# Readiness tracking for the transposed adjacency limits in the attention layer's background scheduling

A Trainium2 kernel in Tile, reviewed for correctness before it was run.

## The reference

~~~python
import numpy as np
import jax
import jax.numpy as jnp
def _softmax(x, axis=-1):
    return jax.nn.softmax(x, axis=axis)
def _gelu(x):
    return jax.nn.gelu(x, approximate=True)
def _silu(x):
    return jax.nn.silu(x)
def _sigmoid(x):
    return jax.nn.sigmoid(x)
def _layernorm(x, axis=-1, eps=1e-5):
    m = jnp.mean(x, axis=axis, keepdims=True)
    v = jnp.var(x, axis=axis, keepdims=True)
    return (x - m) / jnp.sqrt(v + eps)
def _scatter_add(tgt, idx, src, axis=0):
    return tgt.at[idx].add(src)
def _segment_sum(src, seg, n):
    return jax.ops.segment_sum(src, seg, n)
kernel_name = 'mk_adj_preln_d2_adj_256_83421f'
def setup_inputs(seed: int = 0):
    np.random.seed(seed)
    _w = jnp.asarray
    def _rec_inputs():
        import jax
        import jax.numpy as jnp
        _gk = jax.random.key(seed)
        x = -0.0005207 + 1.001 * jax.random.normal(jax.random.fold_in(_gk, 1), (8, 2048, 256), jnp.float32)
        _a = jax.random.bernoulli(jax.random.fold_in(_gk, 2), 0.015625, (2048, 2048))
        _a = jnp.logical_or(_a, jnp.swapaxes(_a, -1, -2))
        _a = jnp.logical_or(_a, jnp.eye(2048, dtype=bool))
        adj = _a.astype(jnp.int32)
        return x, adj
    x, adj = _rec_inputs()
    def _L0_gnn_setup():
        import jax, jax.numpy as jnp
        import numpy as np
        import math
        CHUNK = 256
        NUM_HEADS = 4
        EPS = 1e-05
        key = jax.random.key(seed)
        ks = jax.random.split(key, 12)
        B, N, F = (4, 2048, 256)
        x = jax.random.normal(ks[0], (B, N, F), dtype=jnp.float32)
        adj_matrix = jax.random.randint(ks[1], (N, N), 0, 2, dtype=jnp.int32)
        s = 1.0 / math.sqrt(F)
        Wq = jax.random.normal(ks[2], (F, F), dtype=jnp.float32) * s
        bq = jnp.zeros((F,), dtype=jnp.float32)
        Wk = jax.random.normal(ks[3], (F, F), dtype=jnp.float32) * s
        bk = jnp.zeros((F,), dtype=jnp.float32)
        Wv = jax.random.normal(ks[4], (F, F), dtype=jnp.float32) * s
        bv = jnp.zeros((F,), dtype=jnp.float32)
        Wo = jax.random.normal(ks[5], (F, F), dtype=jnp.float32) * s
        bo = jnp.zeros((F,), dtype=jnp.float32)
        gamma = jnp.ones((F,), dtype=jnp.float32)
        beta = jnp.zeros((F,), dtype=jnp.float32)
        return {'x': x, 'adj_matrix': adj_matrix, 'Wq': Wq, 'bq': bq, 'Wk': Wk, 'bk': bk, 'Wv': Wv, 'bv': bv, 'Wo': Wo, 'bo': bo, 'gamma': gamma, 'beta': beta}
    _L0_gnn_all = _L0_gnn_setup()
    _L0_gnn_in = {k: v for k, v in _L0_gnn_all.items() if k in ('Wq', 'bq', 'Wk', 'bk', 'Wv', 'bv', 'Wo', 'bo', 'gamma', 'beta', )}
    del _L0_gnn_all
    def _L1_gnn_setup():
        import jax, jax.numpy as jnp
        import numpy as np
        IN_DIM = 256
        OUT_DIM = 64
        NUM_HEADS = 4
        ALPHA = 0.2
        NEG_INF = -9000000000000000.0
        key = jax.random.key(seed)
        k1, k2, k3, k4 = jax.random.split(key, 4)
        B, N = (4, 2048)
        h = jax.random.normal(k1, (B, N, IN_DIM), dtype=jnp.float32)
        adj = jax.random.randint(k2, (N, N), 0, 2, dtype=jnp.int32)
        W = jax.random.normal(k3, (IN_DIM, NUM_HEADS * OUT_DIM), dtype=jnp.float32) * (1.0 / np.sqrt(IN_DIM))
        a = jax.random.normal(k4, (2 * OUT_DIM,), dtype=jnp.float32) * (1.0 / np.sqrt(2 * OUT_DIM))
        return {'h': h, 'adj': adj, 'W': W, 'a': a}
    _L1_gnn_all = _L1_gnn_setup()
    _L1_gnn_in = {k: v for k, v in _L1_gnn_all.items() if k in ('W', 'a', )}
    del _L1_gnn_all
    return {
        "x": x,
        "adj": adj,
        "L0_gnn_Wq": _L0_gnn_in["Wq"],
        "L0_gnn_bq": _L0_gnn_in["bq"],
        "L0_gnn_Wk": _L0_gnn_in["Wk"],
        "L0_gnn_bk": _L0_gnn_in["bk"],
        "L0_gnn_Wv": _L0_gnn_in["Wv"],
        "L0_gnn_bv": _L0_gnn_in["bv"],
        "L0_gnn_Wo": _L0_gnn_in["Wo"],
        "L0_gnn_bo": _L0_gnn_in["bo"],
        "L0_gnn_gamma": _L0_gnn_in["gamma"],
        "L0_gnn_beta": _L0_gnn_in["beta"],
        "L1_gnn_W": _L1_gnn_in["W"],
        "L1_gnn_a": _L1_gnn_in["a"],
    }
def reference(x, adj, L0_gnn_Wq, L0_gnn_bq, L0_gnn_Wk, L0_gnn_bk, L0_gnn_Wv, L0_gnn_bv, L0_gnn_Wo, L0_gnn_bo, L0_gnn_gamma, L0_gnn_beta, L1_gnn_W, L1_gnn_a):
    import jax
    import jax.numpy as jnp
    def _L0_gnn_ref(x, adj_matrix, Wq, bq, Wk, bk, Wv, bv, Wo, bo, gamma, beta):
        import jax, jax.numpy as jnp
        import numpy as np
        import math
        CHUNK = 256
        NUM_HEADS = 4
        EPS = 1e-05
        B, N, Fin = x.shape
        H = NUM_HEADS
        Dout = Wq.shape[0]
        Dh = Dout // H
        Nc = N // CHUNK
        q = (x @ Wq.T + bq).reshape(B, N, H, Dh).transpose(0, 2, 1, 3)
        k = (x @ Wk.T + bk).reshape(B, N, H, Dh).transpose(0, 2, 1, 3)
        v = (x @ Wv.T + bv).reshape(B, N, H, Dh).transpose(0, 2, 1, 3)
        kc = k.reshape(B, H, Nc, CHUNK, Dh)
        vc = v.reshape(B, H, Nc, CHUNK, Dh)
        scores = jnp.einsum('bhnd,bhjcd->bhnjc', q, kc) / jnp.sqrt(jnp.asarray(Dh, dtype=q.dtype))
        scores = jnp.clip(scores, -10.0, 10.0)
        mask = adj_matrix.reshape(N, Nc, CHUNK)[None, None]
        scores = jnp.where(mask == 0, jnp.asarray(-10.0, scores.dtype), scores)
        attn = jax.nn.softmax(scores, axis=-1)
        ctx = jnp.einsum('bhnjc,bhjcd->bhnd', attn, vc)
        ctx = ctx.transpose(0, 2, 1, 3).reshape(B, N, Dout)
        out = ctx @ Wo.T + bo
        out = out + x
        mu = jnp.mean(out, axis=-1, keepdims=True)
        var = jnp.mean(jnp.square(out - mu), axis=-1, keepdims=True)
        out = (out - mu) * jax.lax.rsqrt(var + EPS) * gamma + beta
        return out
    def _L1_gnn_ref(h, adj, W, a):
        import jax, jax.numpy as jnp
        import numpy as np
        IN_DIM = 256
        OUT_DIM = 64
        NUM_HEADS = 4
        ALPHA = 0.2
        NEG_INF = -9000000000000000.0
        B, N, _ = h.shape
        H, D = (NUM_HEADS, OUT_DIM)
        q = (h @ W).reshape(B, N, H, D)
        a_src, a_dst = (a[:D], a[D:])
        e_src = jnp.einsum('bnhd,d->bnh', q, a_src)
        e_dst = jnp.einsum('bnhd,d->bnh', q, a_dst)
        e = e_src[:, :, None, :] + e_dst[:, None, :, :]
        e = jnp.where(e >= 0, e, ALPHA * e)
        mask = (adj > 0)[None, :, :, None]
        e = jnp.where(mask, e, NEG_INF)
        attn = jax.nn.softmax(e, axis=2)
        h_prime = jnp.einsum('bijh,bjhd->bihd', attn, q)
        return jax.nn.elu(h_prime.reshape(B, N, H * D))
    h = jnp.maximum(_layernorm(x, axis=-1), 0.0)
    x = x + _L0_gnn_ref(h, adj, L0_gnn_Wq, L0_gnn_bq, L0_gnn_Wk, L0_gnn_bk, L0_gnn_Wv, L0_gnn_bv, L0_gnn_Wo, L0_gnn_bo, L0_gnn_gamma, L0_gnn_beta)
    h = jnp.maximum(_layernorm(x, axis=-1), 0.0)
    x = x + _L1_gnn_ref(h, adj, L1_gnn_W, L1_gnn_a)
    return x
_drawn_inputs = setup_inputs
def setup_inputs(seed=0):
    import zlib
    import numpy as np
    out = dict(_drawn_inputs(seed))
    spreads = {'L0_gnn_bq': (0.0, 0.8),
     'L0_gnn_bk': (0.0, 0.8),
     'L0_gnn_bv': (0.0, 0.1),
     'L0_gnn_bo': (0.0, 0.401),
     'L0_gnn_gamma': (1.0, 0.2),
     'L0_gnn_beta': (0.0, 0.1)}
    factors = {'L1_gnn_a': 4.396}
    for name, (base, spread) in spreads.items():
        noise = np.random.default_rng([zlib.crc32(name.encode()), seed]).standard_normal(out[name].shape)
        drawn = base * np.exp(spread * noise) if base else spread * noise
        out[name] = jnp.asarray(drawn.astype(out[name].dtype))
    for name, factor in factors.items():
        out[name] = (out[name] * factor).astype(out[name].dtype)
    return out
~~~

## The kernel before

This version read memory that it had not written, or went out of bounds:

~~~text
RuntimeError: Attempt to read data for sbuf tensor limit1_157 (id: 28) accessed memory that's partially uninitialized
~~~

~~~python
from contextlib import ExitStack
import concourse.bass as bass
import concourse.tile as tile
from concourse import mybir
from concourse.masks import make_identity
from concourse._compat import with_exitstack
F32 = mybir.dt.float32
BF16 = mybir.dt.bfloat16
I32 = mybir.dt.int32
FP8 = mybir.dt.float8e5
AF = mybir.ActivationFunctionType
ALU = mybir.AluOpType
PSUM = bass.MemoryType.PSUM
P = 128
EPS = 1e-5
GONE = -float(2**53)
NEG_MAX = -3.0e38
EDGE = 80.0
FULL = 57344.0
SHIFT = 30.0
def bcast(ap, axis, n):
    ap = ap.unsqueeze(axis)
    shape = list(ap.shape)
    shape[axis] = n
    return ap.broadcast_to(shape)
def mean_rstd(nc, small, mv, n, tag):
    rstd = small.tile([P, n], F32, tag=tag, name=tag)
    nc.vector.tensor_scalar(rstd, mv[:, :, 1], EPS, None, ALU.add)
    nc.scalar.activation(rstd, rstd, AF.Sqrt)
    nc.vector.reciprocal(rstd, rstd)
    return rstd
def row_stats(nc, small, mv, row):
    st = small.tile([P, 6], F32, tag="st", name="st")
    nc.vector.bn_stats(st, row)
    nc.vector.bn_aggr(mv, st)
@with_exitstack
def gnn_layer(ctx, tc, x, adj, Wq, bq, Wk, bk, Wv, bv, Wo, bo, gamma, beta, x1, ident, dram):
    nc = tc.nc
    B, N, F = x.shape
    H = 4
    DH = F // H
    QB = 512
    NQB = N // QB
    NKT = N // P
    NCH = N // 256
    NT = QB // P
    FC = F // P
    const = ctx.enter_context(tc.tile_pool(name="g_const", bufs=1))
    rows = ctx.enter_context(tc.tile_pool(name="g_rows", bufs=6))
    work = ctx.enter_context(tc.tile_pool(name="g_work", bufs=2))
    small = ctx.enter_context(tc.tile_pool(name="g_small", bufs=4))
    ps_big = ctx.enter_context(tc.tile_pool(name="g_ps_big", bufs=2, space=PSUM))
    ps_one = ctx.enter_context(tc.tile_pool(name="g_ps_one", bufs=1, space=PSUM))
    def aux(dtype=F32):
        n = 512 if dtype == F32 else 1024
        return ps_one.tile([P, n], dtype, tag="aux", name="aux")
    identb = const.tile([P, P], BF16, tag="identb", name="identb")
    nc.vector.tensor_copy(identb, ident)
    ones = const.tile([P, 32], F32, tag="ones", name="ones")
    nc.vector.memset(ones, 1.0)
    ones3 = const.tile([3, P], BF16, tag="ones3", name="ones3")
    nc.vector.memset(ones3, 1.0)
    def load_x(b, blk):
        xb = rows.tile([P, NT, F], F32, tag="x", name="x", bufs=3)
        nc.sync.dma_start(
            xb, x[b, blk * QB : (blk + 1) * QB, :].rearrange("(t p) f -> p t f", p=P)
        )
        return xb
    stats = {}
    def statistics(b):
        mv = small.tile([P, NKT, 2], F32, tag="mv", name="mv", bufs=2)
        for blk in range(NQB):
            xb = load_x(b, blk)
            for t in range(NT):
                row_stats(nc, small, mv[:, blk * NT + t, :], xb[:, t, :])
                if t % 2:
                    yield
        rstd = small.tile([P, NKT], F32, tag="rstd", name="rstd", bufs=3)
        nc.vector.tensor_scalar(rstd, mv[:, :, 1], EPS, None, ALU.add)
        nc.scalar.activation(rstd, rstd, AF.Sqrt)
        nc.vector.reciprocal(rstd, rstd)
        off = small.tile([P, NKT], F32, tag="off", name="off", bufs=3)
        nc.vector.scalar_tensor_tensor(off, mv[:, :, 0], -1.0, rstd, ALU.mult, ALU.mult)
        stats[b] = rstd, off
        yield
    wT = {}
    for name, w in (("q", Wq), ("k", Wk), ("v", Wv), ("o", Wo)):
        raw = work.tile([P, FC, F], F32, tag="o", name="w_raw")
        nc.sync.dma_start(raw, w.rearrange("(c p) f -> p c f", p=P))
        if name == "o":
            got = work.tile([P, FC, F], F32, tag="o", name="w_halves")
            for oc in range(FC):
                nc.vector.tensor_copy(
                    got[:, oc, :].rearrange("p (s h d) -> p h s d", s=2, h=H),
                    raw[:, oc, :].rearrange("p (h s d) -> p h s d", s=2, h=H),
                )
            raw = got
        ps = aux().rearrange("p (c f) -> p c f", c=2)
        for oc in range(FC):
            for ic in range(FC):
                nc.tensor.transpose(
                    ps[:, ic, oc * P : (oc + 1) * P], raw[:, oc, ic * P : (ic + 1) * P], ident
                )
        wT[name] = const.tile([P, FC, F], F32, tag=f"w{name}", name=f"w{name}")
        nc.scalar.copy(wT[name], ps)
    bcol = {}
    for name, v in (("q", bq), ("k", bk)):
        bcol[name] = const.tile([P, FC], F32, tag=f"b{name}", name=f"b{name}")
        nc.sync.dma_start(bcol[name], v.rearrange("(c p) -> p c", p=P))
    brow = {}
    for name, v in (("v", bv), ("gamma", gamma), ("beta", beta)):
        brow[name] = const.tile([P, F], F32, tag=f"r{name}", name=f"r{name}")
        nc.sync.dma_start(brow[name], v.partition_broadcast(P))
    rest = work.tile([1, F], F32, tag="o", name="bo")
    nc.sync.dma_start(rest, bo.unsqueeze(0))
    bo_parts = work.tile([1, 3, F], BF16, tag="o", name="bo_parts")
    for k in range(3):
        nc.vector.tensor_copy(bo_parts[:, k, :], rest)
        if k < 2:
            nc.vector.tensor_tensor(rest, rest, bo_parts[:, k, :], ALU.subtract)
    bo3 = const.tile([3, F], BF16, tag="bo3", name="bo3")
    nc.sync.dma_start(bo3, bo_parts)
    limit = [
        const.tile([P, NKT, QB], FP8, tag=f"limit{qb}", name=f"limit{qb}") for qb in range(NQB)
    ]
    def make_limit(qb):
        for t in range(NT):
            q0 = qb * QB + t * P
            for half in range(2):
                a = rows.tile([P, 1024], I32, tag="E", name="adj_in", bufs=8)
                nc.sync.dma_start(a, adj[q0 : q0 + P, half * 1024 : (half + 1) * 1024])
                m = work.tile([P, 1024], BF16, tag="o", name="mask_in")
                nc.vector.tensor_scalar(m, a, 0.0, 2.0 * EDGE, ALU.not_equal, ALU.mult)
                ps = aux(BF16).rearrange("p (k q) -> p k q", q=P)
                for k in range(8):
                    nc.tensor.transpose(ps[:, k, :], m[:, k * P : (k + 1) * P], identb)
                nc.scalar.activation(
                    limit[qb][:, half * 8 : (half + 1) * 8, t * P : (t + 1) * P],
                    ps, AF.Copy, bias=-EDGE, saturate=False,
                )
                yield
    def project(b, qs, ks, vs):
        rstd, off = stats[b]
        for blk in range(NQB):
            while b and here[0] < ((b - 1) * NQB + (NQB - 1 if blk > 1 else blk)) * NCH + 2 * blk - 2:
                yield False
            xb = load_x(b, blk)
            hT = work.tile([P, FC, QB], F32, tag="hT", name="hT")
            for two in range(NT // 2):
                ps = aux().rearrange("p (t c r) -> p c t r", t=2, c=FC)
                for u in range(2):
                    t = 2 * two + u
                    n = blk * NT + t
                    h = work.tile([P, F], F32, tag="h", name="h")
                    nc.scalar.activation(
                        h, xb[:, t, :], AF.Relu, scale=rstd[:, n : n + 1], bias=off[:, n : n + 1]
                    )
                    for c in range(FC):
                        nc.tensor.transpose(
                            ps[:, c, u, :], h[:, c * P : (c + 1) * P], ident
                        )
                nc.scalar.copy(
                    hT[:, :, two * 256 : (two + 1) * 256].rearrange("p c (t r) -> p c t r", t=2), ps
                )
                yield
            for name, to in (("q", qs), ("k", ks)):
                r = rows.tile(
                    [P, FC, QB], F32, tag=name, name=f"{name}T", bufs=5 if name == "q" else 6
                )
                for oc in range(FC):
                    ps = aux()
                    for ic in range(FC):
                        nc.tensor.matmul(
                            ps,
                            wT[name][:, ic, oc * P : (oc + 1) * P],
                            hT[:, ic, :],
                            start=(ic == 0),
                            stop=(ic == FC - 1),
                        )
                    nc.scalar.activation(
                        r[:, oc, :], ps, AF.Identity, bias=bcol[name][:, oc : oc + 1]
                    )
                    if oc == FC - 1:
                        to.append(r)
                    yield
            r = rows.tile([P, NT, F], F32, tag="v", name="v")
            for two in range(NT // 2):
                ps = aux().rearrange("p (t f) -> p t f", t=2)
                for u in range(2):
                    t = 2 * two + u
                    for ic in range(FC):
                        nc.tensor.matmul(
                            ps[:, u, :],
                            hT[:, ic, t * P : (t + 1) * P],
                            wT["v"][:, ic, :],
                            start=(ic == 0),
                            stop=(ic == FC - 1),
                        )
                nc.vector.tensor_tensor(
                    r[:, 2 * two : 2 * two + 2, :], ps, bcast(brow["v"], 1, 2), ALU.add
                )
                if two == 1:
                    vs.append(r)
                yield
    def scores(qb, kt, hp, qs, ks):
        ps = ps_big.tile([P, 2, QB], F32, tag="big", name="big")
        for hh in range(2):
            own = slice(hh * DH, (hh + 1) * DH)
            nc.tensor.matmul(
                ps[:, hh, :],
                ks[kt // NT][own, hp, (kt % NT) * P : (kt % NT + 1) * P],
                qs[qb][own, hp, :],
                start=True,
                stop=True,
            )
        e = rows.tile([P, 2, QB], F32, tag="E", name="E", bufs=8)
        nc.vector.scalar_tensor_tensor(
            e, ps, -EDGE, bcast(limit[qb][:, kt, :], 1, 2), ALU.max, ALU.min
        )
        nc.scalar.activation(e, e, AF.Exp, scale=0.125)
        return e
    def weigh(kt, es, vs, both, sums, first):
        for part in range(3):
            for h in range(H):
                mine = slice(h * DH + 32 * part, h * DH + 32 * part + 32)
                at = slice(32 * h, 32 * h + 32)
                nc.tensor.matmul(
                    both[at, part, :] if part < 2 else sums[at, :],
                    vs[kt // NT][:, kt % NT, mine] if part < 2 else ones,
                    es[h // 2][:, h % 2, :],
                    start=first,
                    stop=not first,
                )
    def evacuate(both, sums):
        c = work.tile([P, 2, QB], F32, tag="c", name="c", bufs=3)
        nc.scalar.copy(c, both)
        s = work.tile([P, QB], F32, tag="s", name="s")
        nc.scalar.copy(s, sums)
        held = dram.tile([H, QB], F32, tag="sums", name="sums", bufs=3)
        nc.sync.dma_start(held, s[0:P:32, :])
        got = small.tile([P, 16], F32, tag="sum", name="sum")
        nc.sync.dma_start(got, held.rearrange("h (j i) -> (h j) i", i=16))
        return c, got
    def invert(got):
        nc.vector.reciprocal(got, got)
        held = dram.tile([H, QB], F32, tag="inv", name="inv", bufs=3)
        nc.sync.dma_start(held.rearrange("h (j i) -> (h j) i", i=16), got)
        r = work.tile([P, QB], F32, tag="r", name="r")
        for h in range(H):
            nc.sync.dma_start(r[32 * h : 32 * h + 32, :], held[h, :].partition_broadcast(32))
        return r
    def accumulate(acc, c, r, first):
        nc.vector.tensor_tensor(acc if first else c, c, bcast(r, 1, 2), ALU.mult)
        if not first:
            nc.gpsimd.tensor_tensor(acc, acc, c, ALU.add)
    def finish(b, qb, acc):
        rstd, off = stats[b]
        xb = load_x(b, qb)
        o = work.tile([P, NT, F], F32, tag="o", name="o")
        mv2 = small.tile([P, NT, 2], F32, tag="mv2", name="mv2", bufs=2)
        for two in range(NT // 2):
            ps = aux().rearrange("p (t f) -> p t f", t=2)
            for u in range(2):
                t = 2 * two + u
                n = qb * NT + t
                for part in range(2):
                    nc.tensor.matmul(
                        ps[:, u, :],
                        acc[:, part, t * P : (t + 1) * P],
                        wT["o"][:, part, :],
                        start=(part == 0),
                        stop=False,
                    )
                nc.tensor.matmul(ps[:, u, :], ones3, bo3, start=False, stop=True)
                nc.scalar.activation(
                    o[:, t, :], xb[:, t, :], AF.Relu, scale=rstd[:, n : n + 1], bias=off[:, n : n + 1]
                )
            mine = o[:, 2 * two : 2 * two + 2, :]
            nc.vector.tensor_tensor(mine, mine, ps, ALU.add)
            yield
            for u in range(2):
                t = 2 * two + u
                row_stats(nc, small, mv2[:, t, :], o[:, t, :])
            yield
        rstd2 = mean_rstd(nc, small, mv2, NT, "rstd2")
        for t in range(NT):
            nc.vector.tensor_scalar(
                o[:, t, :], o[:, t, :], mv2[:, t, 0:1], rstd2[:, t : t + 1],
                ALU.subtract, ALU.mult,
            )
        nc.gpsimd.tensor_tensor(o, o, bcast(brow["gamma"], 1, NT), ALU.mult)
        nc.gpsimd.tensor_tensor(o, o, bcast(brow["beta"], 1, NT), ALU.add)
        nc.gpsimd.tensor_tensor(o, o, xb, ALU.add)
        nc.sync.dma_start(
            x1[b][qb * QB : (qb + 1) * QB, :].rearrange("(t p) f -> p t f", p=P), o
        )
        yield
    aside = []
    here = [0]
    def advance():
        while aside:
            got = next(aside[0], aside)
            if got is not aside:
                return got is None
            aside.pop(0)
        return False
    def drain(until=lambda: False):
        while not until() and advance():
            pass
    qkv = {}
    def batch(b):
        yield from statistics(b)
        qkv[b] = ([], [], [])
        yield from project(b, *qkv[b])
    steps = [(b, qb, c) for b in range(B) for qb in range(NQB) for c in range(NCH)]
    aside.append(make_limit(0))
    drain()
    aside.append(batch(0))
    accs = {}
    def prepared(step):
        b, qb, c = step
        drain(lambda: b in qkv and len(qkv[b][1]) > c // 2)
        qs, ks, _ = qkv[b]
        for kt in (2 * c, 2 * c + 1):
            es = []
            for hp in range(2):
                es.append(scores(qb, kt, hp, qs, ks))
            yield es
    ready = list(prepared(steps[0]))
    evacuated, inverted = [], []
    for n in range(len(steps) + 2):
        coming = prepared(steps[n + 1]) if n + 1 < len(steps) else iter(())
        following = []
        here[0] = n
        if n < len(steps):
            b, qb, c = steps[n]
            if b == 0 and c == 0 and qb + 1 < NQB:
                aside.append(make_limit(qb + 1))
            if (qb, c) == (0, 2) and b + 1 < B:
                aside.append(batch(b + 1))
            drain(lambda: len(qkv[b][2]) > c // 2)
            both = ps_one.tile([P, 2, QB], F32, tag="both", name="both")
            sums = ps_one.tile([P, QB], F32, tag="sums", name="sums")
        for k in range(2):
            following += [e for e in (next(coming, None),) if e]
            if n < len(steps):
                weigh(2 * c + k, ready[k], qkv[b][2], both, sums, k == 0)
            if k == 1:
                if inverted:
                    (b0, qb0, c0), chunk, r = inverted.pop()
                    if c0 == 0:
                        accs[qb0] = work.tile([P, 2, QB], F32, tag="acc", name="acc")
                    accumulate(accs[qb0], chunk, r, c0 == 0)
                    if c0 == NCH - 1:
                        aside.insert(0, finish(b0, qb0, accs[qb0]))
                if evacuated:
                    step, chunk, got = evacuated.pop()
                    inverted.append((step, chunk, invert(got)))
                if n < len(steps):
                    evacuated.append((steps[n], *evacuate(both, sums)))
            advance()
        ready = following
    drain()
@with_exitstack
def gat_fast(ctx, tc, x1, adj, W, a, out, ident, dram, verdict):
    nc = tc.nc
    B, N, F = out.shape
    H = 4
    D = F // H
    BLK = 512
    NB = N // BLK
    NT = BLK // P
    NI = N // P
    FC = F // P
    const = ctx.enter_context(tc.tile_pool(name="f_const", bufs=1))
    rows = ctx.enter_context(tc.tile_pool(name="f_rows", bufs=6))
    work = ctx.enter_context(tc.tile_pool(name="f_work", bufs=2))
    small = ctx.enter_context(tc.tile_pool(name="f_small", bufs=2))
    ps_ctx = ctx.enter_context(tc.tile_pool(name="f_ps_ctx", bufs=1, space=PSUM))
    ps_pj = ctx.enter_context(tc.tile_pool(name="f_ps_pj", bufs=1, space=PSUM))
    def pj(dtype=F32):
        return ps_pj.tile([P, 1024 if dtype == F32 else 2048], dtype, tag="pj", name="pj")
    identb = const.tile([P, P], BF16, tag="identb", name="identb")
    nc.vector.tensor_copy(identb, ident)
    ones = const.tile([P, 32], F32, tag="ones", name="ones")
    nc.vector.memset(ones, 1.0)
    worst = const.tile([P, 2], F32, tag="worst", name="worst")
    nc.vector.memset(worst, 0.0)
    mask = const.tile([P, NI, N], FP8, tag="mask", name="mask")
    for i in range(NI):
        raw = rows.tile([P, N], I32, tag="e", name="adj_in")
        nc.sync.dma_start(raw, adj[i * P : (i + 1) * P, :])
        m = work.tile([P, N], BF16, tag="z", name="mask_in", bufs=1)
        nc.vector.tensor_scalar(m, raw, 0.0, None, ALU.is_gt)
        ps = pj(BF16).rearrange("p (k q) -> p k q", q=P)
        for k in range(NI):
            nc.tensor.transpose(ps[:, k, :], m[:, k * P : (k + 1) * P], identb)
        nc.scalar.activation(mask[:, :, i * P : (i + 1) * P], ps, AF.Copy, scale=FULL, saturate=False)
    w_sb = const.tile([P, FC, F], F32, tag="w", name="w")
    nc.sync.dma_start(w_sb, W.rearrange("(c p) f -> p c f", p=P))
    a_sb = const.tile([P, 2, D], F32, tag="a", name="a")
    nc.sync.dma_start(a_sb, a.rearrange("(s d) -> s d", s=2).partition_broadcast(P))
    wa = const.tile([P, FC, 64], F32, tag="wa", name="wa")
    nc.vector.memset(wa, 0.0)
    for ic in range(FC):
        for s in range(2):
            prod = small.tile([P, H, D], F32, tag="prod", name="prod")
            nc.vector.tensor_tensor(
                prod, w_sb[:, ic, :].rearrange("p (h d) -> p h d", h=H), bcast(a_sb[:, s, :], 1, H), ALU.mult
            )
            nc.vector.tensor_reduce(
                wa[:, ic, 32 * s : 32 * s + H], prod, mybir.AxisListType.X, ALU.add
            )
    def load_x(b):
        xs = []
        for blk in range(NB):
            xb = rows.tile([P, NT, F], F32, tag="x", name="x", bufs=4)
            nc.sync.dma_start(
                xb, x1[b][blk * BLK : (blk + 1) * BLK, :].rearrange("(t p) f -> p t f", p=P)
            )
            xs.append(xb)
        return xs
    def stats(xs):
        mv = small.tile([P, NI, 2], F32, tag="mv", name="mv")
        for n in range(NI):
            row_stats(nc, small, mv[:, n, :], xs[n // NT][:, n % NT, :])
        return mv, mean_rstd(nc, small, mv, NI, "rstd")
    def turn(blk, xs, mv, rstd):
        ps = pj().rearrange("p (c f) -> p c f", c=2)
        for t in range(NT):
            n = blk * NT + t
            h = work.tile([P, F], F32, tag="h", name="h")
            nc.vector.tensor_scalar(
                h, xs[blk][:, t, :], mv[:, n, 0:1], rstd[:, n : n + 1], ALU.subtract, ALU.mult
            )
            for c in range(FC):
                nc.tensor.transpose(
                    ps[:, c, t * P : (t + 1) * P], h[:, c * P : (c + 1) * P], ident
                )
        hT = work.tile([P, FC, BLK], F32, tag="hT", name="hT", bufs=1)
        nc.scalar.activation(hT, ps, AF.Relu)
        return hT
    def queries(hT):
        ps = pj().rearrange("p (t f) -> p t f", t=NT)
        for t in range(NT):
            for ic in range(FC):
                nc.tensor.matmul(
                    ps[:, t, :],
                    hT[:, ic, t * P : (t + 1) * P],
                    w_sb[:, ic, :],
                    start=(ic == 0),
                    stop=(ic == FC - 1),
                )
        qn = rows.tile([P, NT, F], F32, tag="qn", name="qn", bufs=8)
        nc.scalar.copy(qn, ps)
        return qn
    def terms(blk, hT, er):
        ps = pj()[:64, :BLK]
        for ic in range(FC):
            nc.tensor.matmul(
                ps, wa[:, ic, :], hT[:, ic, :], start=(ic == 0), stop=(ic == FC - 1)
            )
        nc.vector.tensor_copy(er[:, blk * BLK : (blk + 1) * BLK], ps)
    def spread(b, er):
        nc.vector.tensor_reduce(er[:, N : N + 1], er[:, :N], mybir.AxisListType.X, ALU.max)
        nc.vector.tensor_reduce(er[:, N + 1 : N + 2], er[:, :N], mybir.AxisListType.X, ALU.min)
        held = dram.tile([2 * H, N + 2], F32, tag=f"er{b}", name=f"er{b}")
        nc.sync.dma_start(held[:H, :], er[:H, :])
        nc.sync.dma_start(held[H:, :], er[32 : 32 + H, :])
        gm = small.tile([P, 2 * H, 2], F32, tag="gm", name="gm")
        nc.sync.dma_start(gm, held[:, N:].partition_broadcast(P))
        ps = pj().rearrange("p (n k) -> p n k", k=64)
        for n in range(NI):
            nc.tensor.transpose(ps[:, n, :], er[:, n * P : (n + 1) * P], ident[:64, :64])
        off = small.tile([P, H], F32, tag="off", name="off")
        nc.vector.tensor_scalar(off, gm[:, H:, 0], -0.2, -SHIFT, ALU.mult, ALU.add)
        up = small.tile([P, 2, H], F32, tag="up", name="up")
        nc.vector.tensor_tensor(up[:, 0, :], gm[:, :H, 0], gm[:, H:, 0], ALU.add)
        nc.vector.tensor_tensor(up[:, 1, :], gm[:, H:, 0], gm[:, H:, 1], ALU.subtract)
        nc.vector.tensor_scalar(up[:, 1, :], up[:, 1, :], 0.25, None, ALU.mult)
        most = small.tile([P, 1], F32, tag="most", name="most")
        nc.vector.tensor_reduce(most, up, mybir.AxisListType.XY, ALU.max)
        nc.vector.tensor_tensor(worst[:, 0:1], worst[:, 0:1], most, ALU.max)
        up_col = small.tile([P, NI, H], F32, tag="up_col", name="up_col")
        low_col = small.tile([P, NI, H], F32, tag="low_col", name="low_col")
        nc.vector.tensor_tensor(up_col, ps[:, :, 32 : 32 + H], bcast(off, 1, NI), ALU.add)
        nc.vector.scalar_tensor_tensor(
            low_col, ps[:, :, 32 : 32 + H], 0.2, bcast(off, 1, NI), ALU.mult, ALU.add
        )
        nc.scalar.activation(low_col, low_col, AF.Exp)
        return held, up_col, low_col
    def sources(held, hp):
        es = []
        for hh in range(2):
            e = rows.tile([P, N], F32, tag="es", name="es", bufs=4)
            nc.sync.dma_start(e, held[2 * hp + hh, :N].partition_broadcast(P))
            es.append(e)
        return es
    def weights(jt, hp, es, up_col, low_col):
        got = []
        for hh in range(2):
            h = 2 * hp + hh
            e = rows.tile([P, N], F32, tag="e", name="e")
            nc.scalar.activation(e, es[hh], AF.Exp, scale=0.8, bias=up_col[:, jt, h : h + 1])
            nc.vector.scalar_tensor_tensor(
                e, e, low_col[:, jt, h : h + 1], mask[:, jt, :], ALU.max, ALU.min
            )
            got.append(e)
        return got
    def weigh(jt, hp, es, qn, acc, den):
        first, last = jt == 0, jt == NI - 1
        for blk in range(NB):
            for q in range(4):
                nc.tensor.matmul(
                    acc[32 * q : 32 * q + 32, blk, :],
                    qn[jt // NT][:, jt % NT, hp * P + 32 * q : hp * P + 32 * q + 32],
                    es[q // 2][:, blk * BLK : (blk + 1) * BLK],
                    start=first,
                    stop=last,
                )
        for s in range(2):
            for q in range(4):
                blk = 2 * s + q % 2
                nc.tensor.matmul(
                    den[32 * q : 32 * q + 32, s, :],
                    ones,
                    es[q // 2][:, blk * BLK : (blk + 1) * BLK],
                    start=first,
                    stop=last,
                )
    def evacuate(acc, den):
        cT = work.tile([P, NB, BLK], F32, tag="cT", name="cT", bufs=1)
        dT = work.tile([P, 2, BLK], F32, tag="dT", name="dT", bufs=1)
        for blk in range(NB):
            nc.scalar.copy(cT[:, blk, :], acc[:, blk, :])
        for s in range(2):
            nc.vector.tensor_copy(dT[:, s, :], den[:, s, :])
        return cT, dT
    def inverse(dT):
        ps = pj().rearrange("p (s c q r) -> p s c q r", s=2, c=4, q=4)
        for s in range(2):
            for c in range(4):
                nc.tensor.transpose(
                    ps[:, s, c, :, :].rearrange("p q r -> p (q r)"), dT[:, s, c * P : (c + 1) * P], ident
                )
        r = small.tile([P, NI, 2], F32, tag="r", name="r")
        for s in range(2):
            for hh in range(2):
                nc.vector.reciprocal(
                    r.rearrange("p (s u c) h -> p s c u h", s=2, u=2)[:, s, :, :, hh],
                    ps[:, s, :, 2 * hh : 2 * hh + 2, 0],
                )
        most = small.tile([P, 1], F32, tag="most", name="most_r")
        nc.vector.tensor_reduce(most, r, mybir.AxisListType.XY, ALU.max)
        nc.vector.tensor_tensor(worst[:, 1:2], worst[:, 1:2], most, ALU.max)
        return r
    def half(to, blk, hp):
        mine = to[blk * BLK : (blk + 1) * BLK, hp * P : (hp + 1) * P]
        return mine.rearrange("(t p) f -> p t f", p=P)
    def finish(b, hp, two, cT, r):
        ps = pj().rearrange("p (n f) -> p n f", f=P)
        for n in range(8):
            nc.tensor.transpose(
                ps[:, n, :], cT[:, 2 * two + n // NT, (n % NT) * P : (n % NT + 1) * P], ident
            )
        xh = []
        for k in range(2):
            xh.append(work.tile([P, NT, P], F32, tag="xh", name="xh"))
            nc.sync.dma_start(xh[k], half(x1[b], 2 * two + k, hp))
        z = work.tile([P, 8, P], F32, tag="z", name="z", bufs=1)
        nc.vector.tensor_tensor(
            z.rearrange("p n (h d) -> p (n h) d", h=2),
            ps.rearrange("p n (h d) -> p (n h) d", h=2),
            bcast(r[:, 8 * two : 8 * two + 8, :].rearrange("p n h -> p (n h)"), 2, D),
            ALU.mult,
        )
        low = work.tile([P, 8, P], F32, tag="low", name="low", bufs=1)
        nc.scalar.activation(low, z, AF.Relu, scale=-1.0)
        nc.scalar.activation(low, low, AF.Exp, scale=-1.0)
        nc.vector.scalar_tensor_tensor(z, z, 0.0, low, ALU.max, ALU.add)
        for k in range(2):
            nc.vector.scalar_tensor_tensor(
                xh[k], z[:, k * NT : (k + 1) * NT, :], -1.0, xh[k], ALU.add, ALU.add
            )
            nc.sync.dma_start(half(out[b], 2 * two + k, hp), xh[k])
    def preparation(b, got):
        xs = load_x(b)
        mv, rstd = stats(xs)
        er = work.tile([64, N + 2], F32, tag="er", name="er", bufs=1)
        qn = []
        for blk in range(NB):
            hT = turn(blk, xs, mv, rstd)
            yield
            qn.append(queries(hT))
            yield
            terms(blk, hT, er)
            yield
        held, up_col, low_col = spread(b, er)
        got.append((qn, held, up_col, low_col))
        yield
    def ending(b, hp, acc, den):
        cT, dT = evacuate(acc, den)
        yield
        r = inverse(dT)
        yield
        for two in range(2):
            finish(b, hp, two, cT, r)
            yield
    got = []
    for _ in preparation(0, got):
        pass
    qn, held, up_col, low_col = got.pop()
    es = {0: sources(held, 0)}
    ready = weights(0, 0, es[0], up_col, low_col)
    end = iter(())
    for b in range(B):
        prepare = iter(())
        for hp in range(2):
            acc = ps_ctx.tile([P, NB, BLK], F32, tag="acc", name="acc")
            den = ps_ctx.tile([P, 2, BLK], F32, tag="den", name="den")
            for jt in range(NI):
                now = ready
                if hp == 0 and jt == 4:
                    es[1] = sources(held, 1)
                if hp == 0 and jt == 5 and b + 1 < B:
                    prepare = preparation(b + 1, got)
                if jt + 1 < NI:
                    ready = weights(jt + 1, hp, es[hp], up_col, low_col)
                elif hp == 0:
                    ready = weights(0, 1, es[1], up_col, low_col)
                else:
                    for _ in prepare:
                        pass
                    if got:
                        after = got.pop()
                        es = {0: sources(after[1], 0)}
                        ready = weights(0, 0, es[0], after[2], after[3])
                if next(end, end) is end:
                    next(prepare, None)
                weigh(jt, hp, now, qn, acc, den)
            for _ in end:
                pass
            end = ending(b, hp, acc, den)
            next(end)
        if b + 1 < B:
            qn, held, up_col, low_col = after
    for _ in end:
        pass
    bad = small.tile([P, 2], F32, tag="bad", name="bad")
    nc.vector.tensor_scalar(bad[:, 0:1], worst[:, 0:1], 50.0, None, ALU.is_gt)
    nc.vector.tensor_scalar(bad[:, 1:2], worst[:, 1:2], 1e35, None, ALU.is_gt)
    ps = pj()
    nc.tensor.matmul(ps[:1, :2], ones[:, 0:1], bad, start=True, stop=True)
    total = small.tile([1, 1], F32, tag="total", name="total")
    nc.vector.tensor_reduce(total, ps[:1, :2], mybir.AxisListType.X, ALU.add)
    nc.vector.tensor_scalar(verdict, total, 0.0, None, ALU.is_gt)
@with_exitstack
def gat_layer(ctx, tc, x1, adj, W, a, out, ident):
    nc = tc.nc
    B, N, F = out.shape
    H = 4
    D = F // H
    BLK = 512
    NB = N // BLK
    NT = BLK // P
    NI = N // P
    FC = F // P
    const = ctx.enter_context(tc.tile_pool(name="a_const", bufs=1))
    rows = ctx.enter_context(tc.tile_pool(name="a_rows", bufs=5))
    wide = ctx.enter_context(tc.tile_pool(name="a_wide", bufs=3))
    work = ctx.enter_context(tc.tile_pool(name="a_work", bufs=2))
    small = ctx.enter_context(tc.tile_pool(name="a_small", bufs=4))
    ps_big = ctx.enter_context(tc.tile_pool(name="a_ps_big", bufs=2, space=PSUM))
    ps_pj = ctx.enter_context(tc.tile_pool(name="a_ps_pj", bufs=1, space=PSUM))
    ps_o = ctx.enter_context(tc.tile_pool(name="a_ps_o", bufs=2, space=PSUM))
    def load_x(b, blk):
        xb = rows.tile([P, NT, F], F32, tag="x", name="x")
        nc.sync.dma_start(
            xb, x1[b][blk * BLK : (blk + 1) * BLK, :].rearrange("(t p) f -> p t f", p=P)
        )
        return xb
    first = [load_x(0, blk) for blk in range(NB)]
    w_sb = const.tile([P, FC, F], F32, tag="w", name="w")
    nc.sync.dma_start(w_sb, W.rearrange("(c p) f -> p c f", p=P))
    a_src = const.tile([P, 2], F32, tag="a_src", name="a_src")
    nc.vector.memset(a_src, 0.0)
    a_col = const.tile([P, 1], F32, tag="a_col", name="a_col")
    for hh in range(2):
        own = slice(hh * D, (hh + 1) * D)
        nc.sync.dma_start(a_src[own, hh : hh + 1], a[:D].unsqueeze(1))
        nc.sync.dma_start(a_col[own, :], a[D:].unsqueeze(1))
    a_dst = const.tile([P, P], F32, tag="a_dst", name="a_dst")
    nc.vector.tensor_copy(a_dst, a_col.broadcast_to([P, P]))
    mask = []
    for i in range(NI):
        raw = wide.tile([P, N], I32, tag="wide", name="adj_in")
        nc.sync.dma_start(raw, adj[i * P : (i + 1) * P, :])
        m = const.tile([P, N], BF16, tag=f"mask{i}", name=f"mask{i}")
        nc.vector.tensor_scalar(m, raw, 0.0, GONE, ALU.is_le, ALU.mult)
        mask.append(m)
    def pj():
        return ps_pj.tile([P, 1024], F32, tag="pj", name="pj")
    def project(xb):
        mv = small.tile([P, NT, 2], F32, tag="mv", name="mv", bufs=2)
        for t in range(NT):
            row_stats(nc, small, mv[:, t, :], xb[:, t, :])
        rstd = mean_rstd(nc, small, mv, NT, "rstd")
        ps = pj().rearrange("p (c f) -> p c f", c=2)
        for t in range(NT):
            h = work.tile([P, F], F32, tag="h", name="h")
            nc.vector.tensor_scalar(h, xb[:, t, :], mv[:, t, 0:1], 0.0, ALU.subtract, ALU.max)
            nc.scalar.activation(h, h, AF.Copy, scale=rstd[:, t : t + 1])
            for c in range(FC):
                nc.tensor.transpose(
                    ps[:, c, t * P : (t + 1) * P], h[:, c * P : (c + 1) * P], ident
                )
        hT = work.tile([P, FC, BLK], F32, tag="hT", name="hT", bufs=1)
        nc.scalar.copy(hT, ps)
        ps = pj().rearrange("p (t f) -> p t f", t=NT)
        for t in range(NT):
            for ic in range(FC):
                nc.tensor.matmul(
                    ps[:, t, :],
                    hT[:, ic, t * P : (t + 1) * P],
                    w_sb[:, ic, :],
                    start=(ic == 0),
                    stop=(ic == FC - 1),
                )
        qn = rows.tile([P, NT, F], F32, tag="qn", name="qn", bufs=7)
        nc.vector.tensor_copy(qn, ps)
        ps = pj().rearrange("p (c f) -> p c f", c=2)
        for oc in range(FC):
            for ic in range(FC):
                nc.tensor.matmul(
                    ps[:, oc, :],
                    w_sb[:, ic, oc * P : (oc + 1) * P],
                    hT[:, ic, :],
                    start=(ic == 0),
                    stop=(ic == FC - 1),
                )
        qT = rows.tile([P, FC, BLK], F32, tag="qT", name="qT", bufs=4)
        nc.scalar.copy(qT, ps)
        ps = pj()[:, : NT * H].rearrange("p (t h) -> p t h", h=H)
        for t in range(NT):
            for oc in range(FC):
                nc.tensor.matmul(
                    ps[:, t, 2 * oc : 2 * oc + 2],
                    qT[:, oc, t * P : (t + 1) * P],
                    a_src,
                    start=True,
                    stop=True,
                )
        es = small.tile([P, NT, H], F32, tag="es", name="es", bufs=8)
        nc.vector.tensor_scalar(es, ps, 0.8, None, ALU.mult)
        return xb, qn, qT, es
    def destinations(h, blocks):
        own = slice((h % 2) * D, (h % 2 + 1) * D)
        ed = work.tile([P, N], F32, tag="ed", name="ed")
        ed02 = work.tile([P, N], F32, tag="ed02", name="ed02")
        for two in range(NB // 2):
            ps = pj()
            for k in range(2):
                nc.tensor.matmul(
                    ps[:, k * BLK : (k + 1) * BLK],
                    a_dst[own, :],
                    blocks[2 * two + k][2][own, h // 2, :],
                    start=True,
                    stop=True,
                )
            cols = slice(two * 1024, (two + 1) * 1024)
            nc.vector.tensor_copy(ed[:, cols], ps)
            nc.scalar.activation(ed02[:, cols], ps, AF.Copy, scale=0.2)
        return ed, ed02
    def attend(h, i, ed, ed02, blocks):
        es = blocks[i // NT][3]
        e = wide.tile([P, N], F32, tag="wide", name="e")
        nc.vector.scalar_tensor_tensor(
            e, ed, es[:, i % NT, h : h + 1], ed02, ALU.add, ALU.max
        )
        top = small.tile([P, 1], F32, tag="top", name="top")
        nc.vector.tensor_tensor_reduce(
            e, e, mask[i], 1.0, NEG_MAX, ALU.add, ALU.max, top
        )
        nc.vector.tensor_scalar(top, top, -1.0, None, ALU.mult)
        return e, top
    def exponentials(e, top):
        den = small.tile([P, 1], F32, tag="den", name="den")
        nc.scalar.activation(e, e, AF.Exp, bias=top, accum_out=den)
        return den
    def turn(e):
        eT = []
        for half in range(2):
            ps = ps_big.tile([P, 8, P], F32, tag="eT", name="eT_ps")
            for k in range(8):
                j = half * 8 + k
                nc.tensor.transpose(ps[:, k, :], e[:, j * P : (j + 1) * P], ident)
            t = wide.tile([P, 8, P], F32, tag="eT", name="eT")
            nc.scalar.copy(t, ps)
            eT.append(t)
        return eT
    def weigh(h, eT, blocks):
        ps = ps_o.tile([P, D], F32, tag="o", name="o_ps")
        for j in range(NI):
            nc.tensor.matmul(
                ps,
                eT[j // 8][:, j % 8, :],
                blocks[j // NT][1][:, j % NT, h * D : (h + 1) * D],
                start=(j == 0),
                stop=(j == NI - 1),
            )
        return ps
    def finish(b, h, i, ps, den, blocks):
        r = small.tile([P, 1], F32, tag="r", name="r")
        nc.vector.reciprocal(r, den)
        lo = small.tile([P, D], F32, tag="lo", name="lo", bufs=2)
        hi = small.tile([P, D], F32, tag="hi", name="hi", bufs=2)
        nc.vector.tensor_scalar(lo, ps, r, 0.0, ALU.mult, ALU.min)
        nc.vector.tensor_scalar(hi, ps, r, 0.0, ALU.mult, ALU.max)
        nc.scalar.activation(lo, lo, AF.Exp)
        nc.gpsimd.tensor_scalar(lo, lo, -1.0, None, ALU.add)
        nc.gpsimd.tensor_tensor(hi, hi, lo, ALU.add)
        xb = blocks[i // NT][0]
        mine = xb[:, i % NT, h * D : (h + 1) * D]
        nc.gpsimd.tensor_tensor(mine, mine, hi, ALU.add)
        if h == H - 1 and i % NT == NT - 1:
            blk = i // NT
            nc.gpsimd.dma_start(
                out[b, blk * BLK : (blk + 1) * BLK, :].rearrange("(t p) f -> p t f", p=P), xb
            )
    blocks = [project(xb) for xb in first]
    steps = [(h, i) for h in range(H) for i in range(NI)]
    last = len(steps) - 1
    for b in range(B):
        eds = {0: destinations(0, blocks)}
        e, top = attend(*steps[0], *eds[0], blocks)
        den = exponentials(e, top)
        weighed = None
        following = []
        for n, (h, i) in enumerate(steps):
            if n < last:
                h1, i1 = steps[n + 1]
                e1, top1 = attend(h1, i1, *eds[h1], blocks)
            eT = turn(e)
            if n < last:
                den1 = exponentials(e1, top1)
            if n:
                finish(b, *steps[n - 1], *weighed, blocks)
            weighed = weigh(h, eT, blocks), den
            if i == NI // 2 and h + 1 < H:
                eds[h + 1] = destinations(h + 1, blocks)
            if h == H - 1 and i in (5, 9, 13) and b + 1 < B:
                following.append(project(load_x(b + 1, len(following))))
            e, den = e1, den1
        finish(b, *steps[last], *weighed, blocks)
        if b + 1 < B:
            following.append(project(load_x(b + 1, len(following))))
        blocks = following
@with_exitstack
def adj_preln_kernel(
    ctx: ExitStack,
    tc: tile.TileContext,
    x, adj, Wq, bq, Wk, bk, Wv, bv, Wo, bo, gamma, beta, W, a, out,
):
    nc = tc.nc
    B, N, F = x.shape
    const = ctx.enter_context(tc.tile_pool(name="const", bufs=1))
    dram = ctx.enter_context(tc.tile_pool(name="dram", bufs=1, space=bass.MemoryType.DRAM))
    ident = const.tile([P, P], F32, tag="ident", name="ident")
    make_identity(nc, ident)
    x1 = [dram.tile([N, F], F32, tag=f"x1_{b}", name=f"x1_{b}") for b in range(B)]
    gnn_layer(tc, x, adj, Wq, bq, Wk, bk, Wv, bv, Wo, bo, gamma, beta, x1, ident, dram)
    verdict = const.tile([1, 1], I32, tag="verdict", name="verdict")
    gat_fast(tc, x1, adj, W, a, out, ident, dram, verdict)
    with tc.If(nc.values_load(verdict, min_val=0, max_val=1) != 0):
        gat_layer(tc, x1, adj, W, a, out, ident)
_INS = [
    "x", "adj", "L0_gnn_Wq", "L0_gnn_bq", "L0_gnn_Wk", "L0_gnn_bk", "L0_gnn_Wv", "L0_gnn_bv",
    "L0_gnn_Wo", "L0_gnn_bo", "L0_gnn_gamma", "L0_gnn_beta", "L1_gnn_W", "L1_gnn_a",
]
_OUTS = [((8, 2048, 256), "float32")]
def kernel(**inputs):
    import numpy as _np
    import concourse.bacc as _bacc
    import concourse.tile as _tile
    from concourse import mybir as _mybir
    from concourse.bass_utils import run_bass_kernel_spmd as _run
    nc = _bacc.Bacc("TRN2", target_bir_lowering=False, num_devices=1)
    arrays, args = {}, []
    for name in _INS:
        v = _np.ascontiguousarray(inputs[name])
        arrays[f"in_{name}_dram"] = v
        args.append(
            nc.dram_tensor(
                f"in_{name}_dram", v.shape, _mybir.dt.from_np(v.dtype), kind="ExternalInput"
            ).ap()
        )
    for i, (shape, dtype) in enumerate(_OUTS):
        dt = _mybir.dt.from_np(_np.dtype(dtype))
        args.append(nc.dram_tensor(f"out_{i}_dram", shape, dt, kind="ExternalOutput").ap())
    with _tile.TileContext(nc) as tc:
        adj_preln_kernel(tc, *args)
    r = _run(nc, [arrays], core_ids=[0])
    got = tuple(r.results[0][f"out_{i}_dram"] for i in range(len(_OUTS)))
    return got[0]
~~~

## The change

The first layer builds its transposed clipping limits (`limit[qb]`) in background generators that share the `aside` queue with the projections of the next batch. The change records each query block in a new list, `made`, once the last of its eight pieces has been emitted. Before the first scores of a step are emitted, `prepared` now drains the background queue until the limit of its block is recorded there as well as the keys it needs. No score should then be emitted ahead of the limit it reads.

~~~diff
--- before.py
+++ after.py
@@ -122,8 +122,9 @@
     nc.sync.dma_start(bo3, bo_parts)
     limit = [
         const.tile([P, NKT, QB], FP8, tag=f"limit{qb}", name=f"limit{qb}") for qb in range(NQB)
     ]
+    made = []
     def make_limit(qb):
         for t in range(NT):
             q0 = qb * QB + t * P
             for half in range(2):
@@ -137,8 +138,10 @@
                 nc.scalar.activation(
                     limit[qb][:, half * 8 : (half + 1) * 8, t * P : (t + 1) * P],
                     ps, AF.Copy, bias=-EDGE, saturate=False,
                 )
+                if (t, half) == (NT - 1, 1):
+                    made.append(qb)
                 yield
     def project(b, qs, ks, vs):
         rstd, off = stats[b]
         for blk in range(NQB):
@@ -318,9 +321,9 @@
     aside.append(batch(0))
     accs = {}
     def prepared(step):
         b, qb, c = step
-        drain(lambda: b in qkv and len(qkv[b][1]) > c // 2)
+        drain(lambda: qb in made and b in qkv and len(qkv[b][1]) > c // 2)
         qs, ks, _ = qkv[b]
         for kt in (2 * c, 2 * c + 1):
             es = []
             for hp in range(2):
~~~

## The check

The check is the build for the chip, then a run in the instruction-level simulator with its race detector on. The run must end, and the outputs must be finite and agree with the reference within bounds. The ways it can end:

A. it passes
B. a data race: two accesses to the same memory (SBUF, PSUM or DRAM) that nothing orders, a PSUM bank conflict among them
C. a semaphore race: a wait that different increments can meet, or an increment or clear that is not ordered with a wait and can change what the wait sees
D. deadlock or hang: instructions wait on each other for ever, whether the build finds the cycle, the simulator stops, or the run times out
E. NaN or inf turns up in an output or on the way
F. wrong values: finite, but they differ from the reference by more than the check allows
G. a read of memory that was never written or still holds another tile's data, or an access out of bounds
H. the build refuses the kernel: no space, an operand or instruction that the hardware rules do not allow, or a check of the builder such as low-precision accumulation
I. the chip stops the program with an error

## The review, before the run

**What decides the result.** `scores` reads `limit[qb][:, kt, :]`. The only writer is the `nc.scalar.activation` in `make_limit(qb)`. Tile orders accesses by program order, so the write must be emitted before the read. The new guard is `drain(lambda: qb in made and ...)`.

`drain` is `while not until() and advance(): pass`. It also ends when `advance()` returns False, and nothing afterwards checks the condition. `advance()` only ever steps `aside[0]`, and it returns False when that generator yields `False`. `project` does exactly this while its gate is closed.

**qb = 1.**
- At n=0 `make_limit(1)` goes behind `batch(0)`; at n=2 `batch(1)` goes behind both.
- The drains for keys and values finish `batch(0)` by n=6. The two `advance()` calls of n=6 then emit two of the eight pieces.
- At n=7 the old code went straight to `scores`, which matches the "partially uninitialized" message for `limit1`.
- Now the drain emits the other six pieces. `batch(0)` has no gate (`while b and ...`), so nothing stops the drain. This block is fixed.

**qb = 2.**
- `make_limit(2)` is appended at n=8, when `batch(1)` is already in the queue, so `aside = [batch(1), make_limit(2)]`.
- The gate for b=1 is `here[0] < ((b-1)*4 + (3 if blk > 1 else blk))*8 + 2*blk - 2`. It gives -2, 8, 26 and 28 for blk 0 to 3.
- `finish(0, 0, ...)` is inserted at n=9 and uses five steps. By n=14 `batch(1)` has had about eleven: nine of statistics and two of blk 0.
- At n=15, `prepared((0,2,0))` drains. `batch(1)` finishes blk 0 and blk 1, then meets the blk 2 gate with 15 < 26 and yields `False`.
- `advance()` returns False and the drain ends with 2 not in `made`. `make_limit(2)` has not emitted one piece.
- `scores(2, 0, 0, ...)` then reads `limit[2]`, which has no earlier write. `here[0]` cannot move inside the drain, so more draining would not help.

`limit[3]` fails the same way at n=23, since 23 < 26. Both limits are written only after `batch(1)` completes, from about n=28, when batch 0 has already used or begun to use them.

**Build or simulator.** The previous version also emitted the first read of `limit[2]` before any write: its drain at n=15 was already satisfied by the keys. It still built and reached the simulator. A build refusal or a slot deadlock from this order is therefore unlikely. The simulator rejects the unwritten read before NaN can reach an output.

**Checked and found safe.**
- Key slots: four tiles of batch 0 plus two of batch 1 fill `bufs=6`. The seventh waits for gate 26, after the last reads of the first key tile.
- Query slots: `bufs=5`. The sixth tile takes over the qb=0 tile, whose scores were all emitted by n=6.
- Tag `E`: at n=7 four score tiles of step 7 are held and four of the eight slots remain. Each `adj_in` is released after its `tensor_scalar`.
- Tag `o`: the pieces emitted at n=7 have no `finish` in flight beside them.
- PSUM in the first layer: 4 banks for `big`, 2 for `both`, 1 for `sums`, 1 for `aux`, which is eight. This is unchanged.
- Numerics: 160-80 and -80 are exact in float8e5, and -80 times 0.125 is the reference's -10.
- The marker is appended after the last activation (`(t, half) == (NT - 1, 1)`), so `made` itself is truthful.
- The second layer is untouched.

**Least trusted place.** The drain in `prepared` for qb=2 in batch 0, where a closed gate at the head of `aside` ends the wait early.

Chances: A 3%, B 1%, C 1%, D 3%, E 2%, F 2%, G 86%, H 2%, I 0%.

Forecast: G

## The result

The version read memory that it had not written, or went out of bounds.

~~~text
RuntimeError: Attempt to read data for sbuf tensor limit2_158 (id: 29) accessed memory that's uninitialized
~~~

## The repair

A later version passed the same check. Against the failing version:

~~~diff
--- before.py
+++ after.py
@@ -301,11 +301,12 @@
     aside = []
     here = [0]
     def advance():
-        while aside:
-            got = next(aside[0], aside)
-            if got is not aside:
-                return got is None
-            aside.pop(0)
+        for steps_of in list(aside):
+            got = next(steps_of, aside)
+            if got is None:
+                return True
+            if got is aside:
+                aside.remove(steps_of)
         return False
     def drain(until=lambda: False):
         while not until() and advance():
~~~

## Why

**The fault.** The guard added in `prepared` states the right condition, but the loop that enforces it can stop before the condition holds. `drain` is `while not until() and advance():`. It ends on a False from `advance` as well, and `prepared` goes on to `scores` without testing again. `advance` steps only `aside[0]` and ends with `return got is None`. One `yield False` from the generator at the head therefore ends the drain, although generators behind it could still run.

**The order of events**, counted from the code:
- At n=7, `make_limit(1)` is at the head with two of its eight pieces emitted. The drain emits the other six, so `limit[1]` is complete before its first reader.
- `batch(1)` was appended at n=2 and `make_limit(2)` at n=8, so `aside` is `[batch(1), make_limit(2)]`.
- `finish(0, 0, ...)` goes to the head at n=9 and takes five calls. By the end of n=14, `batch(1)` has yielded eleven times: nine from `statistics` and two from block 0 of `project`.
- At n=15, `prepared` for step 16, which is (0, 2, 0), calls `drain` with the test that 2 is in `made`. The gates of batch 1 are -2, 8, 26 and 28. Blocks 0 and 1 run to their end. Block 2 finds 15 < 26 and yields False.
- `advance()` returns False and the drain ends. `make_limit(2)` has emitted nothing.
- `scores(2, 0, ...)` reads `limit[2]` with no write before it in the program.

Tile derives dependencies from the order in which code is emitted. A read with no earlier write has nothing to wait for. The simulator reports `limit2_158` as "uninitialized". The earlier version's message for `limit1_157` said "partially uninitialized", which matches two emitted pieces out of eight there and none here.

**The repair.** `for steps_of in list(aside):` tries the queued generators in turn until one takes a step. A generator that yields False no longer ends the call, because only `if got is None:` leads to `return True`. At n=15 `batch(1)` yields False and the same call then steps `make_limit(2)`. Eight such calls put 2 into `made`, and only then is the score emitted.

`aside.remove(steps_of)` replaces `aside.pop(0)` because the generator that has run out need not be the head. The copy made by `list(aside)` keeps that removal safe inside the loop. Generators are still tried in queue order, so a `finish` inserted at the head keeps its priority.

This is a cure and does not merely silence the check: the writes of the limit are now emitted ahead of its reads. The repair relies on the `made` test that the failing version already had. By the count above, without that test `limit[1]` would still be only two pieces deep at n=7 (not run).

The gate in `project` supplies the False that ends the drain, and the repair leaves it as it is. The slot counts and the second layer play no part in the fault.

**What the evidence does not settle.** The message names the buffer and not the step; n=15 is counted from the code. By the same arithmetic `limit[3]` would have failed at n=23, where 23 < 26, but the run stopped earlier. `drain` can still return unmet if every queued generator is blocked. The passing run shows only that this did no harm in this schedule.

## On a chip

It would do harm on a chip: the first steps that use `limit[2]` would clip and mask their scores with whatever those SBUF bytes held, and by the emission order the real limits come only after those reads, so the attention would be wrong unless those bytes happened to hold the right limits. This rests on the code alone; nothing shown says what unwritten SBUF holds on the chip.

## The review in hindsight

The review was right in letter, buffer and cause. The deciding step was to read `drain` as having two exits, and to ask which of them is taken for each query block: "It also ends when `advance()` returns False, and nothing afterwards checks the condition."

It then did not stop at qb=1, the block that the earlier failure had named and that the change does fix. It counted the queue on to n=15, put numbers into the gate formula, and found 15 < 26 with `make_limit(2)` standing behind `batch(1)`. The tool's message names that buffer, as wholly "uninitialized", in agreement with "`make_limit(2)` has not emitted one piece."

Its argument against a build refusal also held. The version before already emitted the same unwritten read of `limit[2]` and still reached the simulator. No step that the forecast rests on needs correction.

## What to carry to other kernels

When a wait-until loop over cooperative generators can also end because no progress was made, check what the caller does in that case; here it went on as if the condition held. With a single queue, look for a generator that can refuse to advance while the one being waited for stands behind it. After a fix for one buffer of a family, work the schedule out again for every other member, because the queue's contents differ at each: `limit[1]` was cured here and `limit[2]` was not.
